# A change to a kernel

A Trainium2 kernel in Tile for eight cores. Each change is traced through the code before it is run; then its result is given, and at the end why.

## The inputs

From the reference program:

~~~python
kernel_name = 'mk_adj_preln_d2_adj_r2_cf1188'
~~~

The reference program's inputs, by name, type and shape, before any split over the cores:

~~~text
x: bfloat16 [2048, 512]
adj: bfloat16 [2048, 2048]
L1_gnn_W: bfloat16 [8, 512, 64]
L1_gnn_a1: bfloat16 [8, 64]
L1_gnn_a2: bfloat16 [8, 64]
L1_gnn_W1: bfloat16 [256, 512]
L1_gnn_b1: bfloat16 [256]
L1_gnn_W2: bfloat16 [128, 256]
L1_gnn_b2: bfloat16 [128]
L1_gnn_W3: bfloat16 [256, 128]
L1_gnn_b3: bfloat16 [256]
L1_gnn_W4: bfloat16 [512, 256]
L1_gnn_b4: bfloat16 [512]
~~~

## The kernel

This version passes the check below.

~~~python
import contextlib
from concourse import mybir
import concourse.bass as bass
BF = mybir.dt.bfloat16
F32 = mybir.dt.float32
ALU = mybir.AluOpType
AF = mybir.ActivationFunctionType
AX = mybir.AxisListType
GROUPS = [list(range(8))]
K1 = 9
P1 = 11
def input_shard_spec():
    return {}
def kernel(tc, ins, outs):
    nc = tc.nc
    V, A, P, T = nc.vector, nc.scalar, nc.gpsimd, nc.tensor
    x, adj = ins["x"], ins["adj"]
    out = outs[0]
    A.preload_act_table_set("natural_log_exp_and_others")
    def gather(dst, src, i):
        inc = cc.remote_dma_broadcast_einops(dst, src, remote_sem=cc.sems[i], repeat="R p f -> S p R f")
        cc.wait_inc(cc.sems[i], inc, acquire=[dst])
    with contextlib.ExitStack() as es:
        sb = es.enter_context(tc.sbuf_pool(name="sb", bufs=1))
        pt = es.enter_context(tc.psum_pool(name="pt", bufs=2))
        pm = es.enter_context(tc.psum_pool(name="pm", bufs=3))
        pa = es.enter_context(tc.psum_pool(name="pa", bufs=2))
        po = es.enter_context(tc.psum_pool(name="po", bufs=1))
        stat = sb.tile([128, 8, 4], F32, name="stat")
        zf = [sb.tile([128, 8, 512], BF, name=f"zf{t}") for t in range(2)]
        dall = sb.tile([128, 8, 32], F32, name="dall")
        wst = [sb.tile([128, 8, 2, 4, 66], BF, name=f"wst{g}") for g in range(2)]
        ust = [sb.tile([128, 8, 4, 66], BF, name=f"ust{g}") for g in range(2)]
        fin = [sb.tile([128, 8, 512], BF, name=f"fin{t}") for t in range(2)]
        cc = es.enter_context(tc.collective(replica_groups=GROUPS, sems=10,
                                            shared_outs=[stat[:], zf[0][:], zf[1][:], dall[:], wst[0][:], wst[1][:],
                                                         ust[0][:], ust[1][:], fin[0][:], fin[1][:]]))
        ET = mybir.EngineType
        es.enter_context(tc.manual_schedule(engines={ET.PE, ET.Activation, ET.DVE, ET.Pool}))
        ident = sb.tile([128, 128], BF, name="ident")
        onesf = sb.tile([128, 128], BF, name="onesf")
        zeros = sb.tile([128, 512], BF, name="zeros")
        P.memset(onesf[:], 1.0)
        P.affine_select(ident[:], onesf[:], pattern=[[-1, 128]], compare_op=ALU.is_equal, fill=0.0,
                        base=0, channel_multiplier=1)
        V.memset(zeros[:], 0.0)
        epst = sb.tile([128, 1], F32, name="epst")
        V.memset(epst[:], 1e-5)
        l0_cm = tc.sbuf_pool(name="l0", bufs=1)
        l0 = l0_cm.__enter__()
        row0 = nc.sync.partition_id() * 256
        arow = l0.tile([128, 2, 2048], BF, name="arow")
        acol = l0.tile([128, 16, 256], BF, name="acol")
        xo = sb.tile([128, 2, 512], BF, name="xo")
        xf = l0.tile([128, 16, 512], BF, name="xf")
        nc.sync.dma_start(out=xo[:], in_=x[bass.ds(row0, 256), :].rearrange("(t p) f -> p t f", p=128))
        for q in range(4):
            nc.sync.dma_start(out=arow[:, :, q * 512:(q + 1) * 512],
                              in_=adj[bass.ds(row0, 256), q * 512:(q + 1) * 512].rearrange("(t p) m -> p t m", p=128))
        for q in range(4):
            nc.sync.dma_start(out=acol[:, q * 4:(q + 1) * 4, :],
                              in_=adj[q * 512:(q + 1) * 512, bass.ds(row0, 256)].rearrange("(k p) n -> p k n", p=128))
        def load_x(q):
            nc.sync.dma_start(out=xf[:, q * 4:(q + 1) * 4, :],
                              in_=x[q * 512:(q + 1) * 512, :].rearrange("(k p) f -> p k f", p=128))
        for q in range(3):
            load_x(q)
        st = sb.tile([128, 2, 6], F32, name="st")
        mv = sb.tile([128, 2, 2], F32, name="mv")
        for t in range(2):
            V.bn_stats(st[:, t, :], xo[:, t, :])
            V.bn_aggr(mv[:, t, :], st[:, t, :])
        vare = sb.tile([128, 2], F32, name="vare")
        nmean = sb.tile([128, 2], F32, name="nmean")
        V.tensor_scalar(vare[:], mv[:, :, 1], 1e-5, None, op0=ALU.add)
        V.tensor_scalar(nmean[:], mv[:, :, 0], -1.0, None, op0=ALU.mult)
        rsum = sb.tile([128, 2, 5], F32, name="rsum")
        V.memset(rsum[:, :, 4:5], 1.0)
        junk = l0.tile([128, 2, 512], BF, name="junk")
        at = sb.tile([128, 16, 256], BF, name="at")
        sp = l0.tile([128, 16, 256], BF, name="sp")
        rs = sb.tile([128, 2], F32, name="rs")
        for q in range(4):
            A.activation(junk[:, 0, :], arow[:, 0, q * 512:(q + 1) * 512], AF.Copy, scale=0.5, accum_out=rsum[:, 0, q:q + 1])
            V.tensor_scalar(junk[:, 1, :], arow[:, 1, q * 512:(q + 1) * 512], 0.5, 0.0, op0=ALU.mult, op1=ALU.add,
                            accum_out=rsum[:, 1, q:q + 1])
            tp = pt.tile([128, 4, 256], BF, name="tp", tag="tp")
            for kk in range(4):
                for t in range(2):
                    k = q * 4 + kk
                    T.transpose(tp[:, kk, t * 128:(t + 1) * 128], arow[:, t, k * 128:(k + 1) * 128], ident[:])
            if q % 2:
                V.tensor_copy(at[:, q * 4:(q + 1) * 4, :], tp[:])
            else:
                A.copy(at[:, q * 4:(q + 1) * 4, :], tp[:])
        V.tensor_reduce(rs[:], rsum[:], axis=AX.X, op=ALU.add)
        degp = pm.tile([128, 2], F32, name="degp", tag="mm")
        T.matmul(degp[:], lhsT=zeros[:, 0:128], rhs=zeros[:, 0:2], start=True, stop=False, skip_group_check=True)
        for q in range(4):
            for k in range(q * 4, q * 4 + 4):
                for t in range(2):
                    T.matmul(degp[:, t:t + 1], lhsT=acol[:, k, t * 128:(t + 1) * 128], rhs=onesf[:, 0:1], start=False,
                             stop=k == 15, skip_group_check=True)
            if q < 3:
                V.tensor_tensor(sp[:, q * 4:(q + 1) * 4, :], at[:, q * 4:(q + 1) * 4, :], acol[:, q * 4:(q + 1) * 4, :], op=ALU.add)
        deg = sb.tile([128, 2], F32, name="deg")
        qq_ = sb.tile([128, 2], F32, name="qq_")
        pay = sb.tile([128, 2, 2], F32, name="pay")
        dinv = sb.tile([128, 2], F32, name="dinv")
        dhal = sb.tile([128, 2], F32, name="dhal")
        V.scalar_tensor_tensor(deg[:], degp[:], 0.5, rs[:], op0=ALU.mult, op1=ALU.add)
        V.scalar_tensor_tensor(qq_[:], deg[:], 1e-30, vare[:], op0=ALU.max, op1=ALU.mult)
        A.activation(dinv[:], vare[:], AF.Ln)
        A.activation(qq_[:], qq_[:], AF.Ln)
        A.activation(qq_[:], qq_[:], AF.Exp, scale=-0.5)
        A.activation(dinv[:], dinv[:], AF.Exp, scale=0.5)
        V.scalar_tensor_tensor(pay[:, :, 0], deg[:], 0.0, qq_[:], op0=ALU.is_gt, op1=ALU.mult)
        V.tensor_mul(pay[:, :, 1], nmean[:], pay[:, :, 0])
        gather(stat[:], pay[:].rearrange("p t c -> p (t c)"), 0)
        V.tensor_copy(xf[:, 12, 0:1], pay[:, 0, 0:1])
        V.tensor_tensor(sp[:, 12:16, :], at[:, 12:16, :], acol[:, 12:16, :], op=ALU.add)
        load_x(3)
        wsb = sb.tile([128, 4, 8, 64], BF, name="wsb")
        ab = sb.tile([128, 2, 512], BF, name="ab")
        w1 = sb.tile([128, 2, 512], BF, name="w1")
        w2 = sb.tile([128, 256], BF, name="w2")
        w3 = sb.tile([128, 2, 128], BF, name="w3")
        w4 = sb.tile([128, 4, 256], BF, name="w4")
        bb = sb.tile([128, 8], BF, name="bb")
        b4 = sb.tile([128, 512], BF, name="b4")
        for tl in (wsb[:, 0, 0, 0:1], wsb[:, 1, 0, 0:1], wsb[:, 2, 0, 0:1], wsb[:, 3, 0, 0:1], ab[:, 0, 0:1], ab[:, 1, 0:1],
                   w1[:, 0, 0:1], w2[:, 0:1], w3[:, 0, 0:1], w4[:, 0, 0:1], bb[:, 0:1], bb[:, 2:3], bb[:, 3:4], b4[:, 0:1]):
            P.tensor_copy(tl, pay[:, 0, 0:1])
        for kt in range(4):
            nc.sync.dma_start(out=wsb[:, kt], in_=ins["L1_gnn_W"][:, kt * 128:(kt + 1) * 128, :].rearrange("h p d -> p h d"))
        nc.sync.dma_start(out=ab[:, 0, :], in_=ins["L1_gnn_a1"][:, :].flatten().partition_broadcast(128))
        nc.sync.dma_start(out=ab[:, 1, :], in_=ins["L1_gnn_a2"][:, :].flatten().partition_broadcast(128))
        nc.sync.dma_start(out=w1[:], in_=ins["L1_gnn_W1"][:, :].rearrange("(t p) f -> p t f", p=128))
        nc.sync.dma_start(out=w2[:], in_=ins["L1_gnn_W2"][:, :])
        nc.sync.dma_start(out=w3[:], in_=ins["L1_gnn_W3"][:, :].rearrange("(t p) f -> p t f", p=128))
        nc.sync.dma_start(out=w4[:], in_=ins["L1_gnn_W4"][:, :].rearrange("(t p) f -> p t f", p=128))
        nc.sync.dma_start(out=bb[:, 0:2], in_=ins["L1_gnn_b1"][:].rearrange("(t p) -> p t", p=128))
        nc.sync.dma_start(out=bb[:, 2:3], in_=ins["L1_gnn_b2"][:].rearrange("(t p) -> p t", p=128))
        nc.sync.dma_start(out=bb[:, 3:5], in_=ins["L1_gnn_b3"][:].rearrange("(t p) -> p t", p=128))
        nc.sync.dma_start(out=b4[:], in_=ins["L1_gnn_b4"][:].partition_broadcast(128))
        go = l0.tile([128, 2, 512], BF, name="go")
        V.tensor_mul(dinv[:], dinv[:], pay[:, :, 0])
        V.tensor_scalar(dhal[:], dinv[:], 0.5, None, op0=ALU.mult)
        for t in range(2):
            V.tensor_scalar(go[:, t, :], xo[:, t, :], pay[:, t, 0:1], pay[:, t, 1:2], op0=ALU.mult, op1=ALU.add)
            V.tensor_scalar(go[:, t, :], go[:, t, :], 0.0, dinv[:, t:t + 1], op0=ALU.max, op1=ALU.mult)
        mask = sb.tile([128, 16, 256], BF, name="mask")
        V.tensor_scalar(mask[:].rearrange("p (t r) n -> p t r n", t=2), at[:].rearrange("p (r t) n -> p t r n", t=2),
                        0.0, None, op0=ALU.is_gt)
        g = l0.tile([128, 16, 512], BF, name="g")
        for k in range(16):
            sc, bi = stat[:, k // 2, (k % 2) * 2:(k % 2) * 2 + 1], stat[:, k // 2, (k % 2) * 2 + 1:(k % 2) * 2 + 2]
            if k in (1, 3, 6, 8, 10, 12, 14):
                A.activation(g[:, k, :], xf[:, k, :], AF.Relu, bias=bi, scale=sc)
            else:
                V.tensor_scalar(g[:, k, :], xf[:, k, :], sc, bi, op0=ALU.mult, op1=ALU.add)
                V.tensor_scalar(g[:, k, :], g[:, k, :], 0.0, None, op0=ALU.max)
        wa = sb.tile([128, 4, 2, 8], BF, name="wa")
        wt = l0.tile([128, 4, 2, 8, 64], BF, name="wt")
        waf = sb.tile([128, 4, 2, 8], F32, name="waf")
        wrep = sb.tile([128, 4, 8, 128], BF, name="wrep")
        def make_wa(i, cs):
            for c in cs:
                V.tensor_tensor(wt[:, c, i], wsb[:, c], ab[:, i, :].rearrange("p (h d) -> p h d", h=8), op=ALU.mult)
                V.tensor_reduce(waf[:, c, i, :], wt[:, c, i], axis=AX.X, op=ALU.add)
        zo = [l0.tile([128, 512], BF, name=f"zo{t}") for t in range(2)]
        zps = [pm.tile([128, 512], F32, name="zp", tag="mm") for t in range(2)]
        for t, k in [(t, k) for k in range(8) for t in range(2)] + [(t, k) for t in range(2) for k in range(8, 16)]:
            T.matmul(zps[t][:], lhsT=sp[:, k, t * 128:(t + 1) * 128], rhs=g[:, k, :], start=k == 0, stop=k == 15)
        for t in range(2):
            V.scalar_tensor_tensor(zo[t][:], zps[t][:], dhal[:, t:t + 1], go[:, t, :], op0=ALU.mult, op1=ALU.add)
            gather(zf[t][:], zo[t][:], 1 + t)
            make_wa(0, (2 * t, 2 * t + 1))
        V.tensor_copy(wa[:, :, 0], waf[:, :, 0])
        P.tensor_copy(wrep[:], wa[:, :, 0, :].unsqueeze(3).to_broadcast([128, 4, 8, 128]))
        make_wa(1, range(4))
        V.tensor_copy(wa[:, :, 1], waf[:, :, 1])
        bf32 = sb.tile([128, 5], F32, name="bf32")
        V.tensor_copy(bf32[:], bb[:, 0:5])
        w1t = sb.tile([128, 4, 256], BF, name="w1t")
        w2t = sb.tile([128, 2, 128], BF, name="w2t")
        w3t = sb.tile([128, 256], BF, name="w3t")
        w4t = sb.tile([128, 2, 512], BF, name="w4t")
        tp = pt.tile([128, 4, 256], BF, name="tp", tag="tp")
        for c in range(4):
            for t in range(2):
                T.transpose(tp[:, c, t * 128:(t + 1) * 128], w1[:, t, c * 128:(c + 1) * 128], ident[:])
        A.copy(w1t[:], tp[:])
        tp = pt.tile([128, 4, 128], BF, name="tp2", tag="tp")
        for c in range(2):
            T.transpose(tp[:, c, :], w2[:, c * 128:(c + 1) * 128], ident[:])
            T.transpose(tp[:, 2 + c, :], w3[:, c, :], ident[:])
        A.copy(w2t[:], tp[:, 0:2, :])
        A.copy(w3t[:], tp[:, 2:4, :].rearrange("p a b -> p (a b)"))
        tp = pt.tile([128, 2, 512], BF, name="tp3", tag="tp")
        for c in range(2):
            for t in range(4):
                T.transpose(tp[:, c, t * 128:(t + 1) * 128], w4[:, t, c * 128:(c + 1) * 128], ident[:])
        A.copy(w4t[:], tp[:])
        st2 = sb.tile([128, 2, 6], F32, name="st2")
        mv2 = sb.tile([128, 2, 2], F32, name="mv2")
        rs2 = sb.tile([128, 2], F32, name="rs2")
        nb2 = sb.tile([128, 2], F32, name="nb2")
        h2 = sb.tile([128, 2, 512], BF, name="h2")
        h2t = sb.tile([128, 4, 256], BF, name="h2t")
        yps = [pm.tile([128, 512], F32, name="yp", tag="mm") for t in range(2)]
        for t in range(2):
            T.matmul(yps[t][:], lhsT=ident[:], rhs=xo[:, t, :], start=True, stop=False)
        for tt in range(2):
            for t in range(2):
                for r in range(8):
                    T.matmul(yps[t][:], lhsT=at[:, r * 2 + tt, t * 128:(t + 1) * 128], rhs=zf[tt][:, r, :],
                             start=False, stop=tt == 1 and r == 7)
        l0_cm.__exit__(None, None, None)
        at_cm = tc.sbuf_pool(name="att", bufs=1)
        ap_ = at_cm.__enter__()
        wk_cm = tc.sbuf_pool(name="wk", bufs=2)
        wk = wk_cm.__enter__()
        x1b = ap_.tile([128, 2, 512], F32, name="x1b")
        hp = [None, None]
        for t in range(2):
            V.bn_stats(st2[:, t, :], yps[t][:])
            V.bn_aggr(mv2[:, t, :], st2[:, t, :])
            A.activation(rs2[:, t:t + 1], mv2[:, t, 1:2], AF.Ln, bias=epst[:, 0:1])
            A.activation(rs2[:, t:t + 1], rs2[:, t:t + 1], AF.Exp, scale=-0.5)
            V.scalar_tensor_tensor(nb2[:, t:t + 1], mv2[:, t, 0:1], -1.0, rs2[:, t:t + 1], op0=ALU.mult, op1=ALU.mult)
            A.activation(h2[:, t, :], yps[t][:], AF.Relu, bias=nb2[:, t:t + 1], scale=rs2[:, t:t + 1])
            hp[t] = pt.tile([128, 4, 128], BF, name="tph", tag="tp")
            for c in range(4):
                T.transpose(hp[t][:, c, :], h2[:, t, c * 128:(c + 1) * 128], ident[:])
        for t in range(2):
            V.tensor_copy(h2t[:, :, t * 128:(t + 1) * 128], hp[t][:])
        dp = pm.tile([128, 2, 16], F32, name="dp", tag="mm")
        for t in range(2):
            for c in range(4):
                T.matmul(dp[:, t, :], lhsT=h2t[:, c, t * 128:(t + 1) * 128], rhs=wa[:, c].rearrange("p a h -> p (a h)"), start=c == 0, stop=c == 3)
        dso = sb.tile([128, 2, 16], F32, name="dso")
        vo = sb.tile([128, 2, 8], F32, name="vo")
        co = sb.tile([128, 8], F32, name="co")
        rb = ap_.tile([128, 8, 256], BF, name="rb")
        c2 = ap_.tile([128, 16, 8, 2], BF, name="c2")
        negc = ap_.tile([128, 16, 8], F32, name="negc")
        who = [ap_.tile([128, 2, 4, 66], BF, name=f"who{g}") for g in range(2)]
        uo = [ap_.tile([128, 4, 66], BF, name=f"uo{g}") for g in range(2)]
        def make_r(j):
            rp = pm.tile([128, 2, 256], F32, name="rp", tag="mm")
            for b in range(2):
                for c in range(4):
                    T.matmul(rp[:, b, :], lhsT=wrep[:, c, 2 * j + b, :], rhs=h2t[:, c, :], start=c == 0, stop=c == 3)
            A.activation(rb[:, 2 * j:2 * j + 2, :], rp[:], AF.Exp, scale=-0.8)
        def make_who(g):
            wp = pm.tile([128, 2, 4, 64], F32, name="wp", tag="mm")
            for t in range(2):
                for c in range(4):
                    T.matmul(wp[:, t].rearrange("p a d -> p (a d)"), lhsT=h2t[:, c, t * 128:(t + 1) * 128],
                             rhs=wsb[:, c, g * 4:g * 4 + 4].rearrange("p h d -> p (h d)"), start=c == 0, stop=c == 3)
            vg = vo[:, :, g * 4:g * 4 + 4].unsqueeze(3)
            V.tensor_tensor(who[g][:, :, :, 0:64], wp[:], vg.to_broadcast([128, 2, 4, 64]), op=ALU.mult)
            gather(wst[g][:].rearrange("p r t h d -> p r (t h d)"), who[g][:].rearrange("p t h d -> p (t h d)"), 4 + g)
            V.tensor_tensor(uo[g][:], who[g][:, 1], co[:, g * 4:g * 4 + 4].unsqueeze(2).to_broadcast([128, 4, 66]), op=ALU.mult)
            gather(ust[g][:].rearrange("p r h d -> p r (h d)"), uo[g][:].rearrange("p h d -> p (h d)"), 6 + g)
        V.tensor_copy(dso[:], dp[:])
        gather(dall[:], dso[:].rearrange("p t h -> p (t h)"), 3)
        V.tensor_scalar(vo[:], dso[:, :, 8:16], 60.0, -60.0, op0=ALU.min, op1=ALU.max)
        A.activation(co[:], dso[:, 1, 8:16], AF.Exp, scale=0.8)
        A.activation(vo[:], vo[:], AF.Exp, scale=0.2)
        for g in range(2):
            V.tensor_copy(who[g][:, :, :, 64:66], vo[:, :, g * 4:g * 4 + 4].unsqueeze(3).to_broadcast([128, 2, 4, 2]))
        make_who(0)
        make_r(0)
        make_who(1)
        for t in range(2):
            V.tensor_tensor(x1b[:, t, :], yps[t][:], b4[:], op=ALU.add)
        make_r(1)
        for t in range(2):
            A.activation(c2[:, t * 8:t * 8 + 8], dall[:, :, t * 16 + 8:t * 16 + 16].unsqueeze(3).to_broadcast([128, 8, 8, 2]), AF.Exp, scale=0.8)
        V.tensor_scalar(negc[:], c2[:, :, :, 0], -1.0, None, op0=ALU.mult)
        enct = ap_.tile([128, 4, 256], BF, name="enct")
        o1p = po.tile([128, 2, 256], F32, name="o1p")
        T.matmul(o1p[:].rearrange("p a n -> p (a n)"), lhsT=zeros[:, 0:128], rhs=zeros[:], start=True, stop=False, skip_group_check=True)
        accs, ens = {}, {}
        def head(h):
            j, b, g, hh = h // 2, h % 2, h // 4, h % 4
            if b == 0:
                accs[j] = pa.tile([128, 2, 2, 65], F32, name="acc")
                T.matmul(accs[j][:].rearrange("p a t d -> p (a t d)"), lhsT=zeros[:, 0:128], rhs=zeros[:, 0:260], start=True, stop=False, skip_group_check=True)
            acc = accs[j]
            xx = wk.tile([128, 16, 256], BF, name="xx")
            qq = wk.tile([128, 16, 256], BF, name="qq", bufs=3)
            four = "p k (n two) -> p k n two"
            V.tensor_tensor(xx[:, 0:K1].rearrange(four, two=2),
                            rb[:, h, :].unsqueeze(1).to_broadcast([128, K1, 256]).rearrange(four, two=2),
                            c2[:, 0:K1, h, :].unsqueeze(2).to_broadcast([128, K1, 128, 2]), op=ALU.max)
            for k in range(15, K1 - 1, -1):
                A.activation(xx[:, k, :], rb[:, h, :], AF.Relu, bias=negc[:, k, h:h + 1])
            for lo, hi in ((12, 16), (P1, 12)):
                P.tensor_tensor(qq[:, lo:hi], xx[:, lo:hi], mask[:, lo:hi], op=ALU.mult)
            V.tensor_tensor(qq[:, 0:K1], xx[:, 0:K1], mask[:, 0:K1], op=ALU.mult)
            if P1 > K1:
                V.tensor_tensor(qq[:, K1:P1], xx[:, K1:P1], mask[:, K1:P1], op=ALU.mult)
            for t in range(2):
                ns = slice(t * 128, (t + 1) * 128)
                for k in range(K1, 16):
                    T.matmul(acc[:, b, t, :], lhsT=mask[:, k, ns], rhs=ust[g][:, k % 8, hh, 0:65],
                             start=False, stop=False, skip_group_check=True)
                for k in range(16):
                    T.matmul(acc[:, b, t, :], lhsT=qq[:, k, ns], rhs=wst[g][:, k % 8, k // 8, hh, 0:65],
                             start=False, stop=k == 15, skip_group_check=True)
        def norm(j):
            acc = accs[j]
            rd = wk.tile([128, 2, 2], F32, name="rd")
            zz = wk.tile([128, 2, 2, 64], F32, name="zz")
            ee = wk.tile([128, 2, 2, 64], F32, name="ee")
            en = wk.tile([128, 2, 2, 64], BF, name="en")
            V.reciprocal(rd[:], acc[:, :, :, 64])
            V.tensor_tensor(zz[:].rearrange("p t a d -> p a t d"), acc[:, :, :, 0:64], rd[:].unsqueeze(3).to_broadcast([128, 2, 2, 64]), op=ALU.mult)
            V.tensor_scalar(ee[:], zz[:], 0.0, None, op0=ALU.min)
            A.activation(ee[:], ee[:], AF.Exp)
            V.scalar_tensor_tensor(en[:], ee[:], -1.0, zz[:], op0=ALU.add, op1=ALU.max)
            tp = pt.tile([128, 256], BF, name="tpe", tag="tp")
            for t in range(2):
                T.transpose(tp[:, t * 128:(t + 1) * 128], en[:, t].rearrange("p a d -> p (a d)"), ident[:])
            A.copy(enct[:, j, :], tp[:])
            for o in range(2):
                T.matmul(o1p[:, o, :], lhsT=w1t[:, j, o * 128:(o + 1) * 128], rhs=enct[:, j, :], start=False, stop=j == 3, skip_group_check=True)
        for h in range(8):
            head(h)
            if h < 2:
                make_r(2 + h)
            if h >= 3 and h % 2:
                norm((h - 3) // 2)
        norm(3)
        o1 = ap_.tile([128, 2, 256], BF, name="o1")
        o2 = ap_.tile([128, 256], BF, name="o2")
        o3 = ap_.tile([128, 2, 256], BF, name="o3")
        A.activation(o1[:, 0, :], o1p[:, 0, :], AF.Relu, bias=bf32[:, 0:1])
        V.tensor_scalar(o1[:, 1, :], o1p[:, 1, :], bf32[:, 1:2], 0.0, op0=ALU.add, op1=ALU.max)
        mp = pm.tile([128, 256], F32, name="mp", tag="mm")
        for c in range(2):
            T.matmul(mp[:], lhsT=w2t[:, c, :], rhs=o1[:, c, :], start=c == 0, stop=c == 1)
        V.tensor_scalar(o2[:], mp[:], bf32[:, 2:3], 0.0, op0=ALU.add, op1=ALU.max)
        for o in range(2):
            mp = pm.tile([128, 256], F32, name="mp", tag="mm")
            T.matmul(mp[:], lhsT=w3t[:, o * 128:(o + 1) * 128], rhs=o2[:], start=True, stop=True)
            if o == 0:
                A.activation(o3[:, o, :], mp[:], AF.Relu, bias=bf32[:, 3 + o:4 + o])
            else:
                V.tensor_scalar(o3[:, o, :], mp[:], bf32[:, 3 + o:4 + o], 0.0, op0=ALU.add, op1=ALU.max)
        fo = [ap_.tile([128, 512], BF, name=f"fo{t}") for t in range(2)]
        for t in range(2):
            mp = pm.tile([128, 512], F32, name="mp4", tag="mm")
            for c in range(2):
                T.matmul(mp[:], lhsT=o3[:, c, t * 128:(t + 1) * 128], rhs=w4t[:, c, :], start=c == 0, stop=c == 1)
            V.tensor_tensor(fo[t][:], mp[:], x1b[:, t, :], op=ALU.add)
            gather(fin[t][:], fo[t][:], 8 + t)
            nc.sync.dma_start(out=out[:, :].rearrange("(r t p) f -> p r t f", p=128, t=2)[:, :, t, :], in_=fin[t][:])
        wk_cm.__exit__(None, None, None)
        at_cm.__exit__(None, None, None)
~~~

## The check

Each version is built for the chip and then run in the instruction-level simulator with its race detector on. The run must end, and the outputs must be finite and agree with the reference within bounds. A version can fail by a data race, a semaphore race, a deadlock, NaN or inf, wrong values, a read of memory that it has not written, or a refusal by the build. The simulator fills memory that was never written with NaN and refuses most reads of bytes that still belong to an earlier tile. Tile gives a tile its slot at its first write; tiles of one tag take their slots in the order in which the code first writes them, while other ready work may be reordered; a deadlock over slots is found when the kernel is built. The race detector takes semaphore waits and drains, with what follows from them, as order. Queue order serves between TensorE's matmuls and transposes, except in the row-tile case below; on another engine it does not order a compute instruction's write after an earlier compute instruction's read, whatever the distance. It also counts as data races, when nothing orders them, two engines on one PSUM bank and 32-partition quadrant, reads included; two matmuls from different row tiles of one tiling mode into one bank and quadrant; and two Pool instructions in which different Q7 cores both read or both write the same 16 partitions, the cores being counted from each operand's start partition. A wait on an engine's compute instruction covers its earlier compute instructions. Most reads of SBUF or PSUM bytes last written under another tensor's name are refused, padding included.

## Change 1, to the kernel above

~~~diff
--- before.py
+++ after.py
@@ -8,7 +8,8 @@
 AX = mybir.AxisListType
 GROUPS = [list(range(8))]
 K1 = 9
-P1 = 11
+P1 = 10
+NWARM = 9
 def input_shard_spec():
     return {}
 def kernel(tc, ins, outs):
@@ -27,13 +28,14 @@
         pa = es.enter_context(tc.psum_pool(name="pa", bufs=2))
         po = es.enter_context(tc.psum_pool(name="po", bufs=1))
         stat = sb.tile([128, 8, 4], F32, name="stat")
-        zf = [sb.tile([128, 8, 512], BF, name=f"zf{t}") for t in range(2)]
+        zf0 = sb.tile([128, 8, 512], BF, name="zf0")
+        zf1 = [sb.tile([128, 8, 256], BF, name=f"zf1{c}") for c in range(2)]
         dall = sb.tile([128, 8, 32], F32, name="dall")
         wst = [sb.tile([128, 8, 2, 4, 66], BF, name=f"wst{g}") for g in range(2)]
         ust = [sb.tile([128, 8, 4, 66], BF, name=f"ust{g}") for g in range(2)]
         fin = [sb.tile([128, 8, 512], BF, name=f"fin{t}") for t in range(2)]
-        cc = es.enter_context(tc.collective(replica_groups=GROUPS, sems=10,
-                                            shared_outs=[stat[:], zf[0][:], zf[1][:], dall[:], wst[0][:], wst[1][:],
+        cc = es.enter_context(tc.collective(replica_groups=GROUPS, sems=11,
+                                            shared_outs=[stat[:], zf0[:], zf1[0][:], zf1[1][:], dall[:], wst[0][:], wst[1][:],
                                                          ust[0][:], ust[1][:], fin[0][:], fin[1][:]]))
         ET = mybir.EngineType
         es.enter_context(tc.manual_schedule(engines={ET.PE, ET.Activation, ET.DVE, ET.Pool}))
@@ -94,6 +96,10 @@
             else:
                 A.copy(at[:, q * 4:(q + 1) * 4, :], tp[:])
         V.tensor_reduce(rs[:], rsum[:], axis=AX.X, op=ALU.add)
+        o1p = po.tile([128, 2, 256], F32, name="o1p")
+        def warm(n):
+            for _ in range(n):
+                T.matmul(o1p[:].rearrange("p a n -> p (a n)"), lhsT=zeros[:, 0:128], rhs=zeros[:], start=True, stop=False, skip_group_check=True)
         degp = pm.tile([128, 2], F32, name="degp", tag="mm")
         T.matmul(degp[:], lhsT=zeros[:, 0:128], rhs=zeros[:, 0:2], start=True, stop=False, skip_group_check=True)
         for q in range(4):
@@ -103,6 +109,7 @@
                              stop=k == 15, skip_group_check=True)
             if q < 3:
                 V.tensor_tensor(sp[:, q * 4:(q + 1) * 4, :], at[:, q * 4:(q + 1) * 4, :], acol[:, q * 4:(q + 1) * 4, :], op=ALU.add)
+        warm(NWARM)
         deg = sb.tile([128, 2], F32, name="deg")
         qq_ = sb.tile([128, 2], F32, name="qq_")
         pay = sb.tile([128, 2, 2], F32, name="pay")
@@ -170,11 +177,15 @@
                 V.tensor_reduce(waf[:, c, i, :], wt[:, c, i], axis=AX.X, op=ALU.add)
         zo = [l0.tile([128, 512], BF, name=f"zo{t}") for t in range(2)]
         zps = [pm.tile([128, 512], F32, name="zp", tag="mm") for t in range(2)]
-        for t, k in [(t, k) for k in range(8) for t in range(2)] + [(t, k) for t in range(2) for k in range(8, 16)]:
+        for t, k in [(t, k) for k in range(6) for t in range(2)] + [(t, k) for t in range(2) for k in range(6, 16)]:
             T.matmul(zps[t][:], lhsT=sp[:, k, t * 128:(t + 1) * 128], rhs=g[:, k, :], start=k == 0, stop=k == 15)
         for t in range(2):
             V.scalar_tensor_tensor(zo[t][:], zps[t][:], dhal[:, t:t + 1], go[:, t, :], op0=ALU.mult, op1=ALU.add)
-            gather(zf[t][:], zo[t][:], 1 + t)
+            if t == 0:
+                gather(zf0[:], zo[0][:], 1)
+            else:
+                for c in range(2):
+                    gather(zf1[c][:], zo[1][:, c * 256:c * 256 + 256], 2 if c == 0 else 10)
             make_wa(0, (2 * t, 2 * t + 1))
         V.tensor_copy(wa[:, :, 0], waf[:, :, 0])
         P.tensor_copy(wrep[:], wa[:, :, 0, :].unsqueeze(3).to_broadcast([128, 4, 8, 128]))
@@ -210,12 +221,16 @@
         h2t = sb.tile([128, 4, 256], BF, name="h2t")
         yps = [pm.tile([128, 512], F32, name="yp", tag="mm") for t in range(2)]
         for t in range(2):
-            T.matmul(yps[t][:], lhsT=ident[:], rhs=xo[:, t, :], start=True, stop=False)
-        for tt in range(2):
+            for r in range(8):
+                T.matmul(yps[t][:], lhsT=at[:, r * 2, t * 128:(t + 1) * 128], rhs=zf0[:, r, :], start=r == 0, stop=False,
+                         skip_group_check=True)
+        for c in range(2):
             for t in range(2):
                 for r in range(8):
-                    T.matmul(yps[t][:], lhsT=at[:, r * 2 + tt, t * 128:(t + 1) * 128], rhs=zf[tt][:, r, :],
-                             start=False, stop=tt == 1 and r == 7)
+                    T.matmul(yps[t][:, c * 256:c * 256 + 256], lhsT=at[:, r * 2 + 1, t * 128:(t + 1) * 128], rhs=zf1[c][:, r, :],
+                             start=False, stop=False, skip_group_check=True)
+                if c == 1:
+                    T.matmul(yps[t][:], lhsT=ident[:], rhs=xo[:, t, :], start=False, stop=True, skip_group_check=True)
         l0_cm.__exit__(None, None, None)
         at_cm = tc.sbuf_pool(name="att", bufs=1)
         ap_ = at_cm.__enter__()
@@ -231,10 +246,15 @@
             V.scalar_tensor_tensor(nb2[:, t:t + 1], mv2[:, t, 0:1], -1.0, rs2[:, t:t + 1], op0=ALU.mult, op1=ALU.mult)
             A.activation(h2[:, t, :], yps[t][:], AF.Relu, bias=nb2[:, t:t + 1], scale=rs2[:, t:t + 1])
             hp[t] = pt.tile([128, 4, 128], BF, name="tph", tag="tp")
+            warm(3)
             for c in range(4):
                 T.transpose(hp[t][:, c, :], h2[:, t, c * 128:(c + 1) * 128], ident[:])
-        for t in range(2):
-            V.tensor_copy(h2t[:, :, t * 128:(t + 1) * 128], hp[t][:])
+            if t == 0:
+                warm(4)
+        V.tensor_copy(h2t[:, :, 0:128], hp[0][:])
+        V.tensor_tensor(x1b[:, 0, :], yps[0][:], b4[:], op=ALU.add)
+        A.copy(h2t[:, :, 128:256], hp[1][:])
+        warm(1)
         dp = pm.tile([128, 2, 16], F32, name="dp", tag="mm")
         for t in range(2):
             for c in range(4):
@@ -252,7 +272,9 @@
             for b in range(2):
                 for c in range(4):
                     T.matmul(rp[:, b, :], lhsT=wrep[:, c, 2 * j + b, :], rhs=h2t[:, c, :], start=c == 0, stop=c == 3)
-            A.activation(rb[:, 2 * j:2 * j + 2, :], rp[:], AF.Exp, scale=-0.8)
+            return rp
+        def exp_r(j):
+            A.activation(rb[:, 2 * j:2 * j + 2, :], rps[j][:], AF.Exp, scale=-0.8)
         def make_who(g):
             wp = pm.tile([128, 2, 4, 64], F32, name="wp", tag="mm")
             for t in range(2):
@@ -267,74 +289,112 @@
         V.tensor_copy(dso[:], dp[:])
         gather(dall[:], dso[:].rearrange("p t h -> p (t h)"), 3)
         V.tensor_scalar(vo[:], dso[:, :, 8:16], 60.0, -60.0, op0=ALU.min, op1=ALU.max)
+        V.tensor_tensor(x1b[:, 1, :], yps[1][:], b4[:], op=ALU.add)
         A.activation(co[:], dso[:, 1, 8:16], AF.Exp, scale=0.8)
         A.activation(vo[:], vo[:], AF.Exp, scale=0.2)
         for g in range(2):
             V.tensor_copy(who[g][:, :, :, 64:66], vo[:, :, g * 4:g * 4 + 4].unsqueeze(3).to_broadcast([128, 2, 4, 2]))
         make_who(0)
-        make_r(0)
+        rps = [make_r(0)]
+        exp_r(0)
+        for t in range(2):
+            A.activation(c2[:, t * 8:t * 8 + 8], dall[:, :, t * 16 + 8:t * 16 + 16].unsqueeze(3).to_broadcast([128, 8, 8, 2]), AF.Exp, scale=0.8)
         make_who(1)
-        for t in range(2):
-            V.tensor_tensor(x1b[:, t, :], yps[t][:], b4[:], op=ALU.add)
-        make_r(1)
-        for t in range(2):
-            A.activation(c2[:, t * 8:t * 8 + 8], dall[:, :, t * 16 + 8:t * 16 + 16].unsqueeze(3).to_broadcast([128, 8, 8, 2]), AF.Exp, scale=0.8)
         V.tensor_scalar(negc[:], c2[:, :, :, 0], -1.0, None, op0=ALU.mult)
+        rps += [make_r(1), make_r(2)]
         enct = ap_.tile([128, 4, 256], BF, name="enct")
-        o1p = po.tile([128, 2, 256], F32, name="o1p")
-        T.matmul(o1p[:].rearrange("p a n -> p (a n)"), lhsT=zeros[:, 0:128], rhs=zeros[:], start=True, stop=False, skip_group_check=True)
         accs, ens = {}, {}
-        def head(h):
+        def head(h, late):
             j, b, g, hh = h // 2, h % 2, h // 4, h % 4
             if b == 0:
                 accs[j] = pa.tile([128, 2, 2, 65], F32, name="acc")
                 T.matmul(accs[j][:].rearrange("p a t d -> p (a t d)"), lhsT=zeros[:, 0:128], rhs=zeros[:, 0:260], start=True, stop=False, skip_group_check=True)
             acc = accs[j]
-            xx = wk.tile([128, 16, 256], BF, name="xx")
-            qq = wk.tile([128, 16, 256], BF, name="qq", bufs=3)
             four = "p k (n two) -> p k n two"
-            V.tensor_tensor(xx[:, 0:K1].rearrange(four, two=2),
+            xd = wk.tile([128, K1, 256], BF, name="xd")
+            xa = wk.tile([128, 16 - K1, 256], BF, name="xa", bufs=3)
+            qd = wk.tile([128, K1, 256], BF, name="qd", bufs=3)
+            qa = wk.tile([128, 16 - K1, 256], BF, name="qa", bufs=3)
+            V.tensor_tensor(xd[:].rearrange(four, two=2),
                             rb[:, h, :].unsqueeze(1).to_broadcast([128, K1, 256]).rearrange(four, two=2),
                             c2[:, 0:K1, h, :].unsqueeze(2).to_broadcast([128, K1, 128, 2]), op=ALU.max)
+            late()
+            V.tensor_tensor(qd[:], xd[:], mask[:, 0:K1], op=ALU.mult)
             for k in range(15, K1 - 1, -1):
-                A.activation(xx[:, k, :], rb[:, h, :], AF.Relu, bias=negc[:, k, h:h + 1])
-            for lo, hi in ((12, 16), (P1, 12)):
-                P.tensor_tensor(qq[:, lo:hi], xx[:, lo:hi], mask[:, lo:hi], op=ALU.mult)
-            V.tensor_tensor(qq[:, 0:K1], xx[:, 0:K1], mask[:, 0:K1], op=ALU.mult)
-            if P1 > K1:
-                V.tensor_tensor(qq[:, K1:P1], xx[:, K1:P1], mask[:, K1:P1], op=ALU.mult)
-            for t in range(2):
-                ns = slice(t * 128, (t + 1) * 128)
-                for k in range(K1, 16):
-                    T.matmul(acc[:, b, t, :], lhsT=mask[:, k, ns], rhs=ust[g][:, k % 8, hh, 0:65],
-                             start=False, stop=False, skip_group_check=True)
-                for k in range(16):
-                    T.matmul(acc[:, b, t, :], lhsT=qq[:, k, ns], rhs=wst[g][:, k % 8, k // 8, hh, 0:65],
-                             start=False, stop=k == 15, skip_group_check=True)
-        def norm(j):
+                A.activation(xa[:, k - K1, :], rb[:, h, :], AF.Relu, bias=negc[:, k, h:h + 1])
+            for lo, hi in ((13, 16), (P1, 13)):
+                P.tensor_tensor(qa[:, lo - K1:hi - K1], xa[:, lo - K1:hi - K1], mask[:, lo:hi], op=ALU.mult)
+            def mask_late():
+                if P1 > K1:
+                    V.tensor_tensor(qa[:, 0:P1 - K1], xa[:, 0:P1 - K1], mask[:, K1:P1], op=ALU.mult)
+            def mm():
+                for t in range(2):
+                    ns = slice(t * 128, (t + 1) * 128)
+                    for k in range(K1, 16):
+                        T.matmul(acc[:, b, t, :], lhsT=mask[:, k, ns], rhs=ust[g][:, k % 8, hh, 0:65],
+                                 start=False, stop=False, skip_group_check=True)
+                for k in [*range(K1), *range(15, K1 - 1, -1)]:
+                    for t in range(2):
+                        ns = slice(t * 128, (t + 1) * 128)
+                        T.matmul(acc[:, b, t, :], lhsT=qd[:, k, ns] if k < K1 else qa[:, k - K1, ns], rhs=wst[g][:, k % 8, k // 8, hh, 0:65],
+                                 start=False, stop=k == K1, skip_group_check=True)
+            return mask_late, mm
+        zzs, ees, ens, tps = {}, {}, {}, {}
+        def norm_a(j):
             acc = accs[j]
             rd = wk.tile([128, 2, 2], F32, name="rd")
-            zz = wk.tile([128, 2, 2, 64], F32, name="zz")
-            ee = wk.tile([128, 2, 2, 64], F32, name="ee")
-            en = wk.tile([128, 2, 2, 64], BF, name="en")
+            zz = zzs[j] = wk.tile([128, 2, 2, 64], F32, name="zz")
+            ee = ees[j] = wk.tile([128, 2, 2, 64], F32, name="ee")
             V.reciprocal(rd[:], acc[:, :, :, 64])
             V.tensor_tensor(zz[:].rearrange("p t a d -> p a t d"), acc[:, :, :, 0:64], rd[:].unsqueeze(3).to_broadcast([128, 2, 2, 64]), op=ALU.mult)
             V.tensor_scalar(ee[:], zz[:], 0.0, None, op0=ALU.min)
-            A.activation(ee[:], ee[:], AF.Exp)
-            V.scalar_tensor_tensor(en[:], ee[:], -1.0, zz[:], op0=ALU.add, op1=ALU.max)
-            tp = pt.tile([128, 256], BF, name="tpe", tag="tp")
+        def norm_b(j):
+            A.activation(ees[j][:], ees[j][:], AF.Exp)
+        def norm_c(j):
+            en = ens[j] = wk.tile([128, 2, 2, 64], BF, name="en")
+            V.scalar_tensor_tensor(en[:], ees[j][:], -1.0, zzs[j][:], op0=ALU.add, op1=ALU.max)
+        def norm_d(j):
+            tp = tps[j] = pt.tile([128, 256], BF, name="tpe", tag="tp")
             for t in range(2):
-                T.transpose(tp[:, t * 128:(t + 1) * 128], en[:, t].rearrange("p a d -> p (a d)"), ident[:])
-            A.copy(enct[:, j, :], tp[:])
+                T.transpose(tp[:, t * 128:(t + 1) * 128], ens[j][:, t].rearrange("p a d -> p (a d)"), ident[:])
+        def norm_e(j):
+            A.copy(enct[:, j, :], tps[j][:])
+        def norm_f(j):
             for o in range(2):
                 T.matmul(o1p[:, o, :], lhsT=w1t[:, j, o * 128:(o + 1) * 128], rhs=enct[:, j, :], start=False, stop=j == 3, skip_group_check=True)
+        def nothing():
+            pass
+        late = nothing
         for h in range(8):
-            head(h)
+            late, mm = head(h, late)
+            j = (h - 3) // 2
+            if h >= 3 and h % 2:
+                norm_a(j)
+                norm_b(j)
+            mm()
+            if h >= 3 and h % 2:
+                norm_c(j)
+                norm_d(j)
+            if h >= 4 and h % 2 == 0:
+                norm_e((h - 4) // 2)
+                norm_f((h - 4) // 2)
             if h < 2:
-                make_r(2 + h)
-            if h >= 3 and h % 2:
-                norm((h - 3) // 2)
-        norm(3)
+                if h == 0:
+                    exp_r(1)
+                else:
+                    exp_r(2)
+                    rps.append(make_r(3))
+            if h == 2:
+                exp_r(3)
+        late()
+        norm_e(2)
+        norm_f(2)
+        norm_a(3)
+        norm_b(3)
+        norm_c(3)
+        norm_d(3)
+        norm_e(3)
+        norm_f(3)
         o1 = ap_.tile([128, 2, 256], BF, name="o1")
         o2 = ap_.tile([128, 256], BF, name="o2")
         o3 = ap_.tile([128, 2, 256], BF, name="o3")
~~~

### Trace

1. The hunks, in order.
 - Constants: `P1` goes from 11 to 10, and `NWARM = 9` is new.
 - `zf` becomes `zf0` [128,8,512] plus two `zf1` halves [128,8,256]. `sems` goes from 10 to 11, and `shared_outs` is renamed to match.
 - `o1p` (pool `po`) is created early, and `warm(n)` writes zeros to it with `start=True`.
 - `warm(NWARM)` comes after the degree matmuls.
 - The `zps` loop is reordered. The second gather is split over semaphores 2 and 10.
 - `yps`: the group starts on `zf0`, then takes half-bank `zf1` columns, then the `ident`/`xo` term last.
 - Statistics: `warm(3)`, `warm(4)` and `warm(1)` are added, one `h2t` copy moves to ScalarE, and the `x1b` adds move up.
 - `make_r` now returns `rp`, and `exp_r` does the Exp. `c2` moves before `make_who(1)`.
 - `head`: `xx`/`qq` become `xd`, `xa`, `qd`, `qa`. The mask multiply for columns K1:P1 becomes `mask_late`, the matmuls become `mm`, and `norm` becomes `norm_a` to `norm_f`.
 - The driver loop is rewritten.

2. Gathers. `gather(zf1[c][:], zo[1][:, c * 256:c * 256 + 256], 2 if c == 0 else 10)` uses indices 2 and 10. The others use 0, 1, 3, 4/5, 6/7 and 8/9. That is eleven distinct semaphores against `sems=11`, one increment each. Source width 256 matches the destination row of 256. Closed.

3. `warm` and `o1p`. Does a late `warm` wipe an `o1p` partial sum? The last one is `warm(1)` before `dp`, and the first `norm_f` comes at h=4. Every warm writes 512 fp32 columns, one whole 2 KiB bank. The Trainium skill's PSUM page says a `first_mm` matmul clears the bits and overwrites, so the bank ends as zeros with its bits set, and `norm_f` with `start=False` adds onto zeros. `zeros` is memset on VectorE near the top. Banks: pt 2 + pm 3 + pa 2 + po 1 = 8. Closed.

4. `yps`. For each t, r=0 has `start=True` over 512 columns, setting all the bits of that bank. The `zf1` matmuls add to columns 0:256 and then 256:512, and the `ident` matmul adds `xo`. For r=0, `at[:, r * 2]` is block 0 and `at[:, r * 2 + 1]` is block 1, as with the old `r * 2 + tt`. The sum is the old sum in another order. `yps[0]` and `yps[1]` are in different banks, so `bn_stats` on the first does not meet matmuls of the second. Closed.

5. Tag "mm", three slots, in first-write order: degp s0, zp s1, zp s2, yp0 s0, yp1 s1, dp s2, wp0, rp0, wp1, rp1, rp2, rp3, mp. Does any tile wait for a release that queues behind it?
 - wp0 needs yp0: its last reader, `x1b[:, 0, :]`, is issued on VectorE before `dso`.
 - rp0 needs dp, read by the `dso` copy.
 - wp1 needs yp1: its last reader, `x1b[:, 1, :]`, is issued before `make_who(0)`'s multiply.
 - rp1 needs wp0, read by the `who[0]` multiply, and rp2 needs rp0, read by `exp_r(0)`, which is already issued.
 - rp3, at h=1, needs wp1, read by the `who[1]` multiply.
 
 No cycle appears.

6. `rb` producers. Heads 0 and 1 read `exp_r(0)`; heads 2 and 3 read `exp_r(1)`, issued at h=0; heads 4 and 5 read `exp_r(2)`, issued at h=1; heads 6 and 7 read `exp_r(3)`, issued at h=2. Each is before its reader. Closed.

7. Coverage of `qa`. Its shape is [128, 7, 256], index k − 9. GpSimd writes `for lo, hi in ((13, 16), (P1, 13))`, that is k=13..15 (indices 4..6) and k=10..12 (indices 1..3). Index 0, k=9, is written only by `V.tensor_tensor(qa[:, 0:P1 - K1], xa[:, 0:P1 - K1], mask[:, K1:P1], op=ALU.mult)` inside `mask_late`, since P1 − K1 = 1. All seven indices have one writer. `xa` itself is complete: k runs 15 down to 9.

8. When is `mask_late` called? `head(h, late)` calls its parameter `late()`, then returns its own `mask_late`. The driver has `late, mm = head(h, late)`.
 - h=0: `late` is `nothing`. Head 0 writes `xd`, `qd`, `xa` and `qa[1:7]`, and returns its `mask_late`. Then `mm()` runs in the same trip.
 - h=1: `head(1, late)` calls head 0's `mask_late` after the new `xd` maximum. Only here is head 0's `qa[:, 0]` written.
 - h=4: head 3's `mask_late` is called; head 4's own is still pending when `mm()` of head 4 runs.
 - h=7: its `mask_late` is the `late()` after the loop, while its `mm()` ran inside the loop.

9. Does `mm()` read k=9? The line is `for k in [*range(K1), *range(15, K1 - 1, -1)]`, which ends 11, 10, 9. At k=9 the operand is `qa[:, k - K1, ns]`, index 0, with `stop=k == K1`. So on each trip the two closing matmuls (t=0 and t=1) read `qa[:, 0]`, and the code issues its write one trip later, or after the loop for h=7. Putting k=9 last in the matmul order does not help, since the call order still places the whole of `mm` before `mask_late`.

10. Could the dependency tracker turn this round? Dependencies come from the access history in code order. The read at `mm` finds no earlier writer of index 0 in that tile. The later VectorE write finds an earlier reader and becomes a write after read, so it waits for the TensorE read. The order enforced is read first, write second: a stale read by construction, not an unordered race. No TensorE wait on the VectorE write exists, so no cycle arises either.

11. What bytes are there for head 0? `qa` takes its slot at the GpSimd write of indices 4..6. Pools `att` and `wk` open after `l0` exits. `l0` held arow 8, acol 8, xf 16, junk 2, sp 8, go 2, g 16, wt 8 and zo 2 KiB, about 70 KiB. `att` is near 19 KiB, and `xd`, `xa`, `qd`, `qa` take 9 + 10.5 + 13.5 + 10.5 = 43.5 KiB, plus small norm tiles. If `wk` reuses that space, index 0 of the first `qa` holds bytes last written as an `l0` tensor; otherwise the bytes were never written. Either way the read is one the check refuses. Peak space is not raised, because the `l0` phase is larger. From h=3 on, recycled slots would also hold an older `qa`'s bytes.

12. Remaining places. `norm_a(j)` at h=3 reads `accs[0]` after mm(0) and mm(1), and precedes the allocation of `accs[2]` at h=4. `norm_e(2)` and `norm_f(2)` follow the loop, and `norm_d(2)` ran at h=7. The half copy `A.copy(h2t[:, :, 128:256], hp[1][:])` is a bf16 PSUM read at an aligned address, which the skill's PSUM page allows on ScalarE. GpSimd operands `xa`, `mask`, `qa` are all in SBUF. None of these fails.

13. Weighing. One fault stands: the k=9 matmuls of head 0 read `qa[:, 0, ns]` before any write of it, on every schedule. It would first be met as a refused read of unwritten bytes or another tile's bytes, ahead of any NaN or wrong value in an output. The forecast is a failure by such a read.

Verdict before the run: it reads memory that it has not written, or goes out of bounds (chance of passing: 3 in 100).

### Result

The version read memory that it had not written, or went out of bounds.

~~~text
concourse.bass_interp.WorkerFailure: Worker process crashed during simulation: 1 (exit code 1), 3 (exit code 1), 4 (exit code 1), 7 (exit code 1), 8 (exit code 1)
Worker 1 raised RuntimeError: Attempt to read data for sbuf tensor qa_653 (id: 82) accessed memory that's potentially conflicting with
- g_330 (line 162, id: 49)
(The other workers' errors are in this exception's `raised`, and on stderr.)
~~~

## Trying a fix

Steps 8 to 11 found it: "qa_653" is a `qa` tile whose index 0 is read by `mm()` before `mask_late` writes it, and "g_330" is the `l0` tile `g` that last wrote there. Each `mm` must follow its own `mask_late`; delaying `mm` one trip keeps that multiply late.

~~~diff
--- before.py
+++ after.py
@@ -365,6 +365,7 @@
         def nothing():
             pass
-        late = nothing
+        late = mm = nothing
         for h in range(8):
+            prev = mm
             late, mm = head(h, late)
             j = (h - 3) // 2
@@ -372,5 +373,5 @@
                 norm_a(j)
                 norm_b(j)
-            mm()
+            prev()
             if h >= 3 and h % 2:
                 norm_c(j)
@@ -388,4 +389,5 @@
                 exp_r(3)
         late()
+        mm()
         norm_e(2)
         norm_f(2)
~~~

Trip h now issues the matmuls of head h-1 after `head(h, late)` has written that head's `qa[:, 0]`; head 7 closes after the loop. `norm_a(j)` at h=2j+3 still follows both its heads, whose last matmuls go out at 2j+2. A `qa` or `qd` slot returns three heads later, after its readers, and `accs[2]` follows `norm_a(0)`. No tile is added. The remaining risk is a fault elsewhere that the first read hid. Chance of passing: 88 in 100.

The patched version passed the check.

The passing run confirms that every byte of `qa` is now written before its matmul reads it, and that no hidden fault stopped the check; it was not run on a chip. The patch cures the fault. It gives up issuing a head's matmuls in its own trip: at even h from 2 on, they queue behind the zeroing matmul of the next `acc`. Calling `late()` just before `mm()` in the same trip would be another place, untested: `late` is by then that head's own closure, so the call inside `head` should go, and the multiply would lose its delay. "Each `mm` must follow its own `mask_late`" is too wide: only the two matmuls at k = 9 need it.

## Why change 1 failed

Dependencies are taken from the order in which the code issues accesses, so here a write issued after a read of the same bytes is made to wait for that read and cannot feed it. Before the change, the multiply into `qq[:, K1:P1]` stood ahead of the matmuls inside `head`.

A chip would be harmed too (not run): block 9's terms would be summed from stale bytes.

The trace in hindsight. The forecast was right, and the passing run of the patched version bears it out. Steps 8 and 9 decided it: the call order of `mask_late` against `mm`, and k = 9 mapping to index 0. Step 10 correctly ruled out a race or deadlock. Step 11 left open whether the bytes were unwritten or old `l0` data; the message settles it as the latter. Its sums recount: 70 KiB for `l0`, 43.5 KiB for the four head tiles.

Step 2 is false in "one increment each" if it is read as a count: eight senders each add 2, so each semaphore gains 16, or 32 for a Shared destination. The count of eleven semaphores stands.

To carry over. When a loop body is split into closures that are called in a later trip, list for each tile index which call writes it and which reads it, and compare the order of the calls for the first and last trips.
